# A change to a kernel

A Trainium2 kernel in raw Bass. Each change is traced through the code before it is run; then its result is given, and at the end why.

## The inputs

The reference program's inputs, by name, type and shape:

~~~text
x: float32 [32, 128, 128]
ctx_768: float32 [32, 128, 96]
mask_BxS2_bk0: bool [32, 128]
L0_attn_Wq: float32 [128, 128]
L0_attn_bq: float32 [128]
L0_attn_Wk: float32 [128, 128]
L0_attn_bk: float32 [128]
L0_attn_Wv: float32 [128, 128]
L0_attn_bv: float32 [128]
L0_attn_Wo: float32 [128, 128]
L0_attn_bo: float32 [128]
L0_xattn_Wq: float32 [128, 128]
L0_xattn_bq: float32 [128]
L0_xattn_Wk: float32 [96, 128]
L0_xattn_bk: float32 [128]
L0_xattn_Wv: float32 [96, 128]
L0_xattn_bv: float32 [128]
L0_xattn_Wo: float32 [128, 128]
L0_xattn_bo: float32 [128]
L0_ffn_router_w: float32 [128, 8]
L0_ffn_router_b: float32 [8]
L0_ffn_routed_w1: float32 [8, 128, 64]
L0_ffn_routed_w3: float32 [8, 128, 64]
L0_ffn_routed_w2: float32 [8, 64, 128]
L0_ffn_shared_w1: float32 [2, 128, 64]
L0_ffn_shared_w3: float32 [2, 128, 64]
L0_ffn_shared_w2: float32 [2, 64, 128]
L1_attn_W_attn: float32 [128, 384]
L1_attn_b_attn: float32 [384]
L1_attn_W_proj: float32 [128, 128]
L1_attn_b_proj: float32 [128]
L1_xattn_ln_x_g: float32 [96]
L1_xattn_ln_x_b: float32 [96]
L1_xattn_ln_l_g: float32 [128]
L1_xattn_ln_l_b: float32 [128]
L1_xattn_qn_g: float32 [64]
L1_xattn_kn_g: float32 [64]
L1_xattn_Wq: float32 [128, 128]
L1_xattn_Wkv: float32 [256, 96]
L1_xattn_Wlkv: float32 [256, 128]
L1_xattn_Wo: float32 [128, 128]
L1_xattn_bo: float32 [128]
L1_ffn_router_w: float32 [128, 8]
L1_ffn_router_b: float32 [8]
L1_ffn_w1: float32 [8, 128, 512]
L1_ffn_b1: float32 [8, 512]
L1_ffn_w2: float32 [8, 512, 128]
L1_ffn_b2: float32 [8, 128]
~~~

## The kernel

This version passes the check below. Parts that the changes do not touch are left out, as marked.

~~~python
from contextlib import ExitStack
import math
import numpy as np
import concourse.bass as bass
from concourse import mybir
F32, F32R, U8, I32 = mybir.dt.float32, mybir.dt.float32r, mybir.dt.uint8, mybir.dt.int32
ACT, ALU, AX = mybir.ActivationFunctionType, mybir.AluOpType, mybir.AxisListType
P = 128
B, D, DC = 32, 128, 96
H, DH = 16, 8
GB = 4
NG = B // GB
GT = GB * P
# ... lines 14 to 23 left out
TB = 2
TT = TB * P
MOST = B * P // TT
N_TILES = 2 * B * P // TT + E1 - 1
ROW = P + 2
BLANKS = 4
N_ROUTED = -(-((E1 - 1) * B * P + N_TILES * TT) // (P * BLANKS)) * P * BLANKS
NOWHERE = 1 << 20
AW = ["q", "q2", "k", "k2", "v", "o"]
ATT = {"self": 0, "cross": 1, "causal": 2}
N_WEIGHTS = 3 * len(AW) * P
COL_LATENT = 3 * 4
COL_V0 = COL_LATENT + 6
COL_RELU = COL_V0 + 1
# ... lines 38 to 45 left out
C_ID, C_ONES, C_MASK = 0, P, 5 * P
# ... lines 47 to 61 left out
C_TILE_ROW = C_TILE + N_TILES
C_HOME = C_TILE_ROW + N_TILES
N_CONST = C_HOME + 2 * B
PHASE_SEMS = 70
def phase_semaphores(nc, ctx, phase, kind):
    numbers = sorted(nc.free_semaphores)[-2 * PHASE_SEMS:]
    own, other = (numbers[i * PHASE_SEMS:(i + 1) * PHASE_SEMS] for i in (phase % 2, 1 - phase % 2))
    free = iter(own)
    def sem(name):
        return ctx.enter_context(nc.semaphore(f"{kind}_{name}", num=next(free)))
    return sem, range(other[0], other[-1] + 1)
# ... lines 73 to 78 left out
        block = ctx.enter_context(nc.Block())
        consts_in, weights_in, rows_in, x_in = sem("consts_in"), sem("weights_in"), sem("rows_in"), sem("x_in")
        split, ones_zero, blank_made = sem("weights_hi_done"), sem("ones_zero"), sem("blank_made")
        turned = sem("weights_turned")
        @block.sync
        def _(sp):
            def load_group(sp, G, done):
                sp.dma_start(sb["x"][:, G * GT:(G + 1) * GT].rearrange("p (b d) -> p b d", d=D),
                             x[G * GB:(G + 1) * GB].rearrange("b p d -> p b d")).then_inc(done, 16)
            sp.dma_start(staged[:, :], consts[:, 0:N_CONST_R]).then_inc(consts_in, 16)
            load_group(sp, 0, x_in)
            sp.dma_start(staged_w[:, :], weights).then_inc(weights_in, 16)
            load_group(sp, 1, x_in)
            for G in range(2, NG):
                load_group(sp, G, ready["x"])
            for name, tile, src in later:
                sp.dma_start(sb[tile][:, :], src).then_inc(ready[name], 16)
            sp.wait_ge(blank_made, 2)
            sp.dma_start(routed.rearrange("(p n r) c -> p n (r c)", p=P, r=BLANKS),
                         sb["blank"][:, :, :].rearrange("p r c -> p (r c)").unsqueeze(1)
                         .broadcast_to([P, N_ROUTED // (P * BLANKS), BLANKS * ROW])).then_inc(ready["blank"], 16)
            sp.wait_ge(x_in, 32)
        @block.gpsimd
        def _(pool):
            pool.memset(sb["head_ones"][:, :, :], 0.0).then_inc(ones_zero, 1)
            pool.memset(sb["blank"][:, :, :], 0.0).then_inc(blank_made, 1)
            pool.wait_ge(blank_made, 1)
            pool.memset(sb["blank"][:, :, P].bitcast(I32), NOWHERE).then_inc(blank_made, 1)
            for m in sb["maxes"]:
                pool.memset(m[:, :], 0.0)
            for v in sb["v"]:
                pool.memset(v[:, :, :, :], 0.0)
            pool.wait_ge(ones_zero, 1)
            for j in range(U):
                pool.memset(sb["head_ones"][:, j, DH * j:DH * (j + 1)], 1.0)
        @block.scalar
        def _(act):
            act.dma_start(sb["const"][:, :], consts[:, N_CONST_R:N_CONST]).then_inc(rows_in, 16)
            act.dma_start(sb["cols"][:, :], cols).then_inc(rows_in, 16)
            act.dma_start(sb["rows"][:, :], rows).then_inc(rows_in, 16)
            w_out = weights.rearrange("p (a n c) -> p a n c", n=len(AW), c=P)[:, :, AW.index("o"), :]
            act.dma_start(sb["w_out"][:, :].rearrange("p (a c) -> p a c", c=P), w_out).then_inc(rows_in, 16)
            act.wait_ge(consts_in, 16)
            act.activation(sb["const_r"][:, :], staged[:, :], ACT.Copy)
            act.activation(sb["ident"][:, :], staged[:, C_ID:C_ID + P], ACT.Copy)
# ... lines 124 to 144 left out
            dve.tensor_copy(sb["w_hi"][:, :], staged_w[:, :]).then_inc(split, 1)
            dve.tensor_copy(sb["rows_hi"][:, :], sb["rows"][:, 0:N_ROWS_R]).then_inc(split, 1)
            dve.wait_ge(split, 2)
            dve.tensor_tensor(sb["w_lo"][:, :], staged_w[:, :], sb["w_hi"][:, :].bitcast(F32), ALU.subtract)
# ... lines 149 to 175 left out
def attention(nc, phase, kinds, sb, bank, context=None, x_ready=None):
    NBT, NGT = len(kinds) * B, len(kinds) * NG
    scale = float(DH) ** -0.5
    KEY, QUERY = 0, 1
    def kind(n):
        return kinds[n // B]
    def of_group(G):
        return kinds[G // NG]
    def weight(G, name, rows=P):
# ... lines 185 to 199 left out
    def x_group(G, tile="x"):
        return sb[tile][:, G % NG * GT:(G % NG + 1) * GT]
    S, T = bank[:, 0:2 * GT], bank[:, 2 * GT:6 * GT]
    OM, PB = bank[:, 6 * GT:7 * GT], bank[:, 7 * GT:8 * GT]
# ... lines 204 to 227 left out
    PIECES = ("k", "k2", "q", "q2", "v")
    pb_uses = count("PE", ("y", "x", "c") + PIECES)
# ... lines 230 to 232 left out
    with ExitStack() as ctx:
        def buf(name, shape, dt=F32):
            return ctx.enter_context(nc.sbuf_tensor(f"{kinds[0]}_{name}", shape, dt))
        sem, used_before = phase_semaphores(nc, ctx, phase, kinds[0])
# ... lines 237 to 263 left out
        pb_read = sem("pb_read")
        max_done, clipped = sem("max_done"), sem("clipped")
        recip_done, heads_done, x_kept = sem("recip_done"), sem("heads_done"), sem("x_kept")
        power_done, var_done, rstd_made, rstd_done = (sem("power_done"), sem("var_done"), sem("rstd_made"),
# ... lines 268 to 274 stand in the diff
        def rows_of(u):
            return slice(32 * u, 32 * u + 32)
        def batch_cols(n):
            return slice((n % GB) * P, (n % GB + 1) * P)
# ... lines 279 to 281 left out
        def _(pe):
            def split_matmul(out, l, r):
                pe.matmul(out, l[0], r[0], start=True, stop=False)
                pe.matmul(out, l[0], r[1], start=False, stop=False)
                return pe.matmul(out, l[1], r[0], start=False, stop=True)
# ... lines 287 to 417 left out
        def _(act):
# ... lines 419 to 446 left out
            def layernorm(G):
# ... lines 448 to 450 left out
                for b in range(GB):
                    op = act.activation(xn[:, b, :], x_of(GB * G + b), ACT.Identity,
                                        scale=rstd[:, b:b + 1], bias=shift_ln[:, b:b + 1])
                op.then_inc(xn_done, 1)
            def round_inputs(G):
                act.wait_ge(x_transposed, G + 1)
                act.activation(x_hi[:, :], PB, ACT.Copy).then_inc(x_hi_done, 1)
            def round_context(G):
                act.wait_ge(c_transposed, G - G0 + 1)
                act.activation(c_hi[:, :], PB[0:DC, :], ACT.Copy).then_inc(c_hi_done, 1)
            for step, i in steps("ACT"):
# ... lines 462 to 467 left out
                elif step in ("kh", "qh"):
                    hi_of(i, "kq".index(step[0]))
                elif step == "xh":
                    round_inputs(i)
                elif step == "ch":
# ... lines 473 to 478 stand in the diff
                dve.wait_ge(scored, 2 * n + pair + 1)
# ... lines 480 to 482 left out
                dve.tensor_reduce(out.rearrange("p j u -> p u j"), S.rearrange("p (u j k) -> p u j k", u=2, j=U),
                                  AX.X, ALU.max, negate=True).then_inc(max_done, 1)
            def clip_scores(n, pair):
                dve.wait_ge(keyed, 2 * (n - B0) + pair + 1)
                t = T[:, 2 * pair * GT:(2 * pair + 2) * GT]
                dve.tensor_scalar(t, t, CLAMP / scale, -CLAMP / scale, ALU.min, ALU.max).then_inc(clipped, 1)
# ... lines 489 to 514 left out
            def moments(G):
                if of_group(G) == "self" and G >= 2:
                    dve.wait_ge(x_ready, 16 * (NG - 2))
                if G >= NG:
                    dve.wait_ge(pb_read, pb_uses["y", GB * (G - NG) + GB - 1])
# ... lines 520 to 528 left out
            def input_lo(G):
                dve.wait_ge(x_hi_done, G + 1)
                dve.tensor_tensor(x_lo[:, :], PB, x_hi[:, :].bitcast(F32), ALU.subtract).then_inc(pb_read, 1)
# ... lines 532 to 538 stand in the diff
                dve.wait_ge(lo_done, remainders[("kl", "ql")[i], G])
                c = 2 * (G % NG) + i
                dve.tensor_reduce(sb["lo_sums"][:, c:c + 1], kq_lo[i][G % 2][:, :].bitcast(F32),
                                  AX.X, ALU.add).then_inc(lo_summed, 1)
# ... lines 543 to 548 stand in the diff
                    clip_scores(i, int(step[1]))
# ... lines 550 to 570 left out
        def _(pool):
            def reciprocal_deviation(G):
# ... lines 573 to 582 left out
                pool.wait_ge(rstd_made, G + 1)
# ... lines 584 to 591 stand in the diff
                last = max(pb_uses["kq"[i], G], pb_uses[("k2", "q2")[i], G])
                pool.wait_ge(pb_read, last)
# ... lines 594 to 596 left out
                pool.tensor_tensor(full[i][:, :], by_cos[i][:, :, :].rearrange("p b t -> p (b t)"),
                                   by_sin[i][:, :, :].rearrange("p b t -> p (b t)"), ALU.add).then_inc(full_done, 1)
            def lo_of(G, i):
                pool.wait_ge(hi_done, rounded[("kh", "qh")[i], G])
                if G > 1:
                    pool.wait_ge(shifted, 2 * (GB * G - GB))
                    if of_group(G - 2) == "cross":
                        pool.wait_ge(lo_summed, sums[("ks", "qs")[i], G - 2])
                pool.tensor_tensor(kq_lo[i][G % 2][:, :], full[i][:, :], kq_hi[i][G % 2][:, :].bitcast(F32),
                                   ALU.subtract).then_inc(lo_done, 1)
# ... lines 607 to 628 left out
            pool.sem_clear(used_before)
            pool.memset(power[:, :], -0.5).then_inc(power_done, 1)
            pool.wait_ge(power_done, 1)
            for step, i in steps("POOL"):
# ... lines 633 to 640 left out
                elif step in ("kl", "ql"):
                    lo_of(i, "kq".index(step[0]))
                elif step == "rs":
# ... lines 644 to 732 stand in the diff
    H1, H3, GATE, YT, TR, LG = ps[0:2], ps[2:4], ps[4], ps[5], ps[6], ps[7]
    cr = sb["const_r"]
# ... lines 735 to 740 stand in the diff
        def buf(name, shape, dt=F32):
            return ctx.enter_context(nc.sbuf_tensor(f"ffn0_{name}", shape, dt))
        sem, used_before = phase_semaphores(nc, ctx, phase, "ffn0")
        raw = sb["raw_ffn0"]
        w_hi, w_lo = buf("w_hi", [P, WU + E0], F32R), buf("w_lo", [P, WU + E0], F32R)
# ... lines 746 to 758 left out
        g_parts = [buf(f"g_parts{i}", [2 * E0, GT], F32R) for i in range(2)]
        silu = [buf(f"silu{i}", [P, GT]) for i in range(2)]
        gate = [buf(f"gate{i}", [P, GT]) for i in range(2)]
# ... lines 762 to 767 stand in the diff
        y_summed, y_back = sem("y_summed"), sem("y_back")
        x_hi_done, x_lo_done, e_done, g_done = sem("x_hi_done"), sem("x_lo_done"), sem("e_done"), sem("g_done")
        silu_done, gate_copied, y_copied = sem("silu_done"), sem("gate_copied"), sem("y_copied")
        stats_done, mean_done, shift_done, xn_done = sem("stats_done"), sem("mean_done"), sem("shift_done"), sem("xn_done")
        routed, x_added = sem("routed"), sem("x_added")
        product_done, gated, shared_done = sem("product_done"), sem("gated"), sem("shared_done")
        constants, var_done, rstd_done, passed = sem("constants"), sem("var_done"), sem("rstd_done"), sem("passed")
# ... lines 775 to 789 stand in the diff
            return hidden[k % 2] if k < NB - 1 else hidden[2]
        @block.tensor
        def _(pe):
            def split_matmul(out, l, r, start=True, stop=True):
                pe.matmul(out, l[0], r[0], start=start, stop=False)
                pe.matmul(out, l[0], r[1], start=False, stop=False)
                return pe.matmul(out, l[1], r[0], start=False, stop=stop)
            def weight(c, width=P):
                return w_hi[:, c:c + width], w_lo[:, c:c + width]
            def xs(n, cols=slice(0, GT)):
                return x_hi[n % 2][:, cols], x_lo[n % 2][:, cols]
            def up(it, n, k):
# ... lines 802 to 807 stand in the diff
                if i - 1 > 0:
                    pe.wait_ge(product_done, it * (2 * NB) + (i - 1))
                split_matmul(H3[i % 2][:, :], weight((NB + k) * P), xs(n)).then_inc(h3_made, 1)
# ... lines 811 to 816 stand in the diff
                pe.matmul(GATE[:, :], sel, g_parts[n % 2][:, :], start=True, stop=True).then_inc(gate_spread, 1)
# ... lines 818 to 827 left out
            def transpose_x(it, n):
                pe.wait_ge(xn_done, it * 2 + (n + 1))
                if n - 2 > 0:
# ... lines 831 to 841 stand in the diff
                    mm = split_matmul(LG[:, b * E0:(b + 1) * E0], xs(n, slice(b * P, (b + 1) * P)), weight(WU, E0))
                mm.then_inc(logits_made, 1)
            def transpose_gates(it, n):
                pe.wait_ge(routed, it * (2 * RS) + (RS * (n + 1)))
                for b in range(GB):
                    mm = pe.transpose(LG[0:2 * E0, b * P:(b + 1) * P], gate_parts[:, b, :].bitcast(F32), sb["ident"][:, :])
                mm.then_inc(g_transposed, 1)
# ... lines 849 to 854 stand in the diff
                    mm = pe.transpose(TR[:, b * P:(b + 1) * P], y[:, b * P:(b + 1) * P], sb["ident"][:, :])
                mm.then_inc(y_back, 1)
            def slot(it, n):
                if there(it, n + 1) and not there(it, n):
                    transpose_x(it, n + 1)
                for k in range(NB):
                    if there(it, n):
                        up(it, n, k)
                        if k < NB - 1:
                            spread_gate(it, n, k)
                    if k == 0 and there(it, n) and there(it, n + 1):
                        transpose_x(it, n + 1)
                    if k >= 2 and there(it, n):
                        down(it, n, k - 2)
                    elif k < 2 and there(it, n - 1):
# ... lines 870 to 880 stand in the diff
            def copy(out, src, done):
                act.activation(out, src, ACT.Copy).then_inc(done, 1)
            def make_silu(it, n, k):
# ... lines 884 to 887 left out
                act.activation(silu[i % 2][:, :], H1[i % 2][:, :], ACT.Silu).then_inc(silu_done, 1)
# ... lines 889 to 894 left out
            def normalise(it, G):
# ... lines 896 to 898 left out
                for b in range(GB):
# ... lines 900 to 905 stand in the diff
                        input_hi(it, n + 1)
                    if there(it, n):
                        make_silu(it, n, k)
                        if k < NB - 1:
                            copy_gate(it, n, k)
                    if k == 0 and there(it, n) and there(it, n + 1):
                        input_hi(it, n + 1)
                    if k == 1 and there(it, n - 1):
                        act.wait_ge(y_summed, it * (2 * NB) + (NB * n))
# ... lines 915 to 920 stand in the diff
                        act.wait_ge(g_transposed, it * 2 + (n + 2))
                        if n - 1 >= 0:
                            act.wait_ge(gate_spread, it * (2 * NB - 2) + ((NB - 1) * n))
                        copy(g_parts[(n + 1) % 2][:, :], LG[0:2 * E0, :], g_done)
            def input_hi(it, n):
                act.wait_ge(x_transposed, it * 2 + (n + 1))
# ... lines 927 to 935 stand in the diff
            def make_product(it, n, k):
# ... lines 937 to 948 left out
                dve.tensor_tensor(out[:, :], silu[i % 2][:, :], H3[i % 2][:, :], ALU.mult).then_inc(product_done, 1)
            def by_expert(x):
                return x.unsqueeze(2).broadcast_to([P, GB, E0])
            def route(it, n, steps):
                base = RS * n
                for s in steps:
# ... lines 955 to 991 left out
                    elif s == 17:
                        op = dve.tensor_tensor(gates[:, :, :], shares[:, 0, :, :], shares[:, 1, :, :], ALU.add)
                    elif s == 18:
                        op = dve.tensor_copy(gate_parts[:, :, 0:E0], gates[:, :, :])
                    else:
# ... lines 997 to 1003 stand in the diff
                    dve.wait_ge(shift_done, it * 2 + G)
# ... lines 1005 to 1016 left out
            def input_lo(it, n):
# ... lines 1018 to 1023 stand in the diff
                        input_lo(it, n + 1)
                    if there(it, n):
                        make_product(it, n, k)
# ... lines 1027 to 1033 stand in the diff
                        route(it, n + 1, range(7, 13))
                    if k == 2 and there(it, n + 2):
                        shift(it, n + 2)
                    if k == 3 and there(it, n + 1):
                        route(it, n + 1, range(13, RS))
                    if k == NB - 1 and there(it, n - 1):
                        dve.wait_ge(y_back, it * 2 + n)
# ... lines 1041 to 1049 stand in the diff
            def gate_hidden(it, n, k):
# ... lines 1051 to 1069 left out
            def second_exp(it, n):
                pool.wait_ge(routed, it * (2 * RS) + (RS * n + 13))
# ... lines 1072 to 1086 stand in the diff
            run(pool, slot)
def relu_experts(nc, phase, sb, ps, w, routed, returned, out):
    X = sb["x"]
    HT, YT, TI, TO = ps[0:2], ps[2:4], ps[4], ps[5]
    tile_src, tile_w, tile_b = sb["tile_src"], sb["tile_w"], sb["tile_b"]
    NX, NY, NW = 8, 4, 4
    with ExitStack() as ctx:
        def buf(name, shape, dt=F32):
            return ctx.enter_context(nc.sbuf_tensor(f"relu_{name}", shape, dt))
        sem, used_before = phase_semaphores(nc, ctx, phase, "relu")
        w_tile = [buf(f"w_tile{i}", [P, 2 * F1]) for i in range(NW)]
        slots = [buf(f"slots{i}", [P, TB, ROW]) for i in range(NX)]
        back = [buf(f"back{k}", [P, B * D]) for k in range(2)]
# ... lines 1100 to 1106 left out
        s_done = sem("s_done")
# ... lines 1108 to 1116 stand in the diff
            def transpose_in(t):
# ... lines 1118 to 1162 left out
        def _(act):
            def rectify(t, c, r):
# ... lines 1165 to 1168 left out
                act.activation(hidden[i % C1][:, :], HT[i % 2][:, 0:TT], ACT.Relu,
                               bias=sb["cols"][:, bass.ds(r + (COL_RELU + c), 1)]).then_inc(hidden_done, 1)
            def add_bias(t, r):
# ... lines 1172 to 1174 left out
                act.activation(y_t[t % 2][:, :], YT[t % 2][:, 0:TT], ACT.Identity,
                               bias=sb["cols"][:, bass.ds(r + (COL_RELU + C1), 1)]).then_inc(y_t_done, 1)
            r_before = None
            for t in range(N_TILES):
                r = act.value_load(tile_b[0:1, t:t + 1], min_val=0, max_val=(E1 - 1) * (C1 + 1))
                for c in range(C1):
                    rectify(t, c, r)
                    if c == 1 and t > 0:
# ... lines 1183 to 1188 stand in the diff
                dve.wait_ge(transposed, t + 1)
# ... lines 1190 to 1192 left out
            def weigh(t):
                dve.wait_ge(y_back, t + 1)
                if t >= NY:
                    dve.wait_ge(y_sent[t % NY], 16 * TB * (t // NY))
# ... lines 1197 to 1205 left out
            weigh(N_TILES - 1)
# ... lines 1207 to 1213 stand in the diff
                        .then_inc(x_added, 1)
        @block.gpsimd
        def _(pool):
            def send(t):
                pool.wait_ge(y_done, t + 1)
                for b in range(TB):
                    pool.indirect_dma_start(
                        returned[:, :], bass.IndirectOffsetOnAxis(ap=slots[t % NX][:, b, P:P + 1].bitcast(I32), axis=0),
                        y[t % NY][:, b, :], None, bounds_check=2 * B * P - 1, oob_is_err=False).then_inc(y_sent[t % NY], 16)
            pool.sem_clear(used_before)
            for t in range(N_TILES):
                send(t)
        @block.sync
        def _(sp):
            for t in range(N_TILES):
                at = sp.value_load(tile_w[0:1, t:t + 1], min_val=0, max_val=(E1 - 1) * P)
                if t >= NW:
                    sp.wait_ge(y_summed, C1 * (t - NW + 1))
                sp.dma_start(w_tile[t % NW][:, :], w[bass.ds(at, P), :]).then_inc(w_in[t % NW], 16)
                row = sp.value_load(tile_src[0:1, t:t + 1], min_val=0, max_val=N_ROUTED - TT)
                if t >= NX:
                    before = t - NX
                    sp.wait_ge(y_sent[before % NY], 16 * TB * (before // NY + 1))
                sp.dma_start(slots[t % NX][:, :, :], routed[bass.ds(row, TT), :].rearrange("(b p) r -> p b r", p=P))\
# ... lines 1238 to 1252 stand in the diff
    X = sb["x"]
    TR, PL, PC, KT, S, T, O, M = ps
    cr, cols = sb["const_r"], sb["cols"]
    ident, ident_r = sb["ident"][:, :], cr[:, C_ID:C_ID + P]
# ... lines 1257 to 1262 left out
    PB = 2 * GB
# ... lines 1264 to 1299 left out
        def buf(name, shape, dt=F32):
            return ctx.enter_context(nc.sbuf_tensor(f"latent_{name}", shape, dt))
        sem, used_before = phase_semaphores(nc, ctx, phase, "latent")
        raw = sb["raw_xattn1"]
        w_hi, w_lo = buf("w_hi", [P, 5 * P], F32R), buf("w_lo", [P, 5 * P], F32R)
        wo = raw[:, 5 * P:6 * P]
# ... lines 1306 to 1333 left out
        rows = [buf(f"rows{i}", [P, 2, GB, ROW]) for i in range(4)]
# ... lines 1335 to 1340 left out
        base, ranked, chosen = buf("base", [P, E1]), buf("ranked", [P, PB, E1]), buf("chosen", [P, 2, PB, E1])
# ... lines 1342 to 1363 left out
        neg_max_done, x_added = sem("neg_max_done"), sem("x_added")
# ... lines 1365 to 1367 left out
        ctx_loaded, passed = sem("ctx_loaded"), sem("passed")
# ... lines 1369 to 1377 left out
        block = ctx.enter_context(nc.Block())
# ... lines 1379 to 1407 left out
            def split_matmul(out, l, r, start=True, stop=True):
                pe.matmul(out, l[0], r[0], start=start, stop=False)
                pe.matmul(out, l[0], r[1], start=False, stop=False)
                return pe.matmul(out, l[1], r[0], start=False, stop=stop)
# ... lines 1412 to 1847 left out
            for step, i in steps("DVE"):
# ... lines 1849 to 1928 left out
        def _(sp):
            for G in range(NG):
                if G > 0:
                    sp.wait_ge(c_normal, G)
                sp.dma_start(ctx_in[:, :, :], t["ctx_768"][G * GB:(G + 1) * GB, :, :].rearrange("b p d -> p b d"))\
                    .then_inc(ctx_loaded, 16)
            for i in range(4):
                sp.wait_ge(scattered[i], SENT * len(range(i, NG, 4)))
def decoder(nc, t, out):
    with ExitStack() as ctx:
        def buf(name, shape, dt=F32):
            return ctx.enter_context(nc.sbuf_tensor(name, shape, dt))
        def sem(name):
            return ctx.enter_context(nc.semaphore(name))
        sb = {
            "x": buf("x_all", [P, B * D]),
            "const_r": buf("const_r", [P, N_CONST_R], F32R),
            "ident": buf("ident", [P, P]),
            "const": buf("const", [P, N_CONST - N_CONST_R]),
            "cols": buf("cols", [P, N_COLS]),
# ... lines 1949 to 1955 left out
        bank = ctx.enter_context(nc.psum_tensor("bank", [P, 8 * GT], F32))[:, :]
        ps = [bank[:, i * GT:(i + 1) * GT] for i in range(8)]
        ready = {name: sem(f"{name}_weights_in") for name in ("x", "blank", "ffn0", "xattn1")}
        routed = nc.dram_tensor("routed", (N_ROUTED, ROW), F32, kind="Internal").ap()
        returned = nc.dram_tensor("returned", (2 * B * P, D), F32, kind="Internal").ap()
        sb["blank"] = buf("blank", [P, BLANKS, ROW])
        with ExitStack() as early:
            def buf(name, shape, dt=F32):
                return early.enter_context(nc.sbuf_tensor(name, shape, dt))
# ... lines 1965 to 1973 left out
            load_setup(nc, t["x"], t["weights"], t["cols"], t["rows"], t["consts"],
                       [("ffn0", "raw_ffn0", t["w_ffn0"]), ("xattn1", "raw_xattn1", t["w_xattn1"]),
                        ("xattn1", "mask_by_row", t["mask_by_row"]), ("xattn1", "mask_by_col", t["mask_by_col"])],
                       sb, sem, ready, routed)
            with ExitStack() as kept:
# ... lines 1979 to 1992 stand in the diff
    c[:, C_ID:C_ID + P] = eye
# ... lines 1994 to 2004 left out
    c[:, C_DESCEND:C_DESCEND + E1] = E1 - np.arange(E1)
    c[:, C_FILL:C_FILL + MOST] = TT * np.arange(MOST)
# ... lines 2007 to 2013 stand in the diff
    hidden = np.triu(np.ones((P, P), np.float32), 1) * np.float32(MASKED)
# ... lines 2015 to 2017 left out
        for part in range(parts):
# ... lines 2019 to 2037 left out
    rows_of = lambda v: np.broadcast_to(v, (P, len(v)))
    pad = lambda w: np.concatenate([w, np.zeros((P - len(w),) + w.shape[1:], w.dtype)])
    wq, wk, wv, wo = (i["L0_attn_" + n].T for n in ("Wq", "Wk", "Wv", "Wo"))
    bq, bk = i["L0_attn_bq"], i["L0_attn_bk"]
    w = [wq, wq[:, half], wk, wk[:, half], wv, wo]
    cols = [bq, bq[half], bk, bk[half]]
# ... lines 2044 to 2059 left out
    rows = bo + [xa["bo"]] + bv + [i["L0_ffn_router_b"], i["L1_ffn_router_b"]]
# ... lines 2061 to 2064 left out
    w_ffn1 = np.concatenate([i["L1_ffn_w1"], i["L1_ffn_w2"].reshape(E1, C1, P, D).transpose(0, 2, 1, 3).reshape(E1, P, F1)],
                            2).reshape(E1 * P, 2 * F1)
# ... lines 2067 to 2095 left out
~~~

## The check

Each version is built for the chip and then run in the instruction-level simulator with its race detector on. The run must end, and the outputs must be finite and agree with the reference within bounds. A version can fail by a data race, a semaphore race, a deadlock, NaN or inf, wrong values, a read of memory that it has not written, or a refusal by the build. The simulator fills memory that was never written with NaN and refuses most reads of bytes that still belong to an earlier tile.

## Change 1, to the kernel above

~~~diff
--- before.py
+++ after.py
@@ -268,7 +268,7 @@
                                                       sem("rstd_done"))
         full_done, lo_done, k_masked, q_masked = sem("full_done"), sem("lo_done"), sem("k_masked"), sem("q_masked")
         max_clipped, biased, lo_summed = sem("max_clipped"), sem("biased"), sem("lo_summed")
-        ctx_loaded = sem("ctx_loaded")
+        ctx_loaded, keys_summed, keys_rounded = sem("ctx_loaded"), sem("keys_summed"), sem("keys_rounded")
         block = ctx.enter_context(nc.Block())
         B0 = kinds.index("cross") * B if "cross" in kinds else NBT
         G0 = B0 // GB
@@ -473,6 +473,9 @@
                     round_context(i)
                 elif step == "ln":
                     layernorm(i)
+            if "cross" in kinds:
+                act.wait_ge(keys_summed, NG)
+                act.activation(sb["key_hi"][:, :], sb["key_sums"][:, :], ACT.Copy).then_inc(keys_rounded, 1)
         @block.vector
         def _(dve):
             def head_max(n, pair):
@@ -532,7 +535,7 @@
             def context_sums(G):
                 dve.wait_ge(c_hi_done, G - G0 + 1)
                 dve.tensor_reduce(sb["key_sums"][:, G % NG * GB:(G % NG + 1) * GB],
-                                  PB[0:DC, :].rearrange("p (b k) -> p b k", k=P), AX.X, ALU.add)
+                                  PB[0:DC, :].rearrange("p (b k) -> p b k", k=P), AX.X, ALU.add).then_inc(keys_summed, 1)
             def context_lo(G):
                 dve.tensor_tensor(c_lo[:, :], PB[0:DC, :], c_hi[:, :].bitcast(F32), ALU.subtract).then_inc(pb_read, 1)
             def sum_lo(G, i):
@@ -543,6 +546,8 @@
             def add_output(n):
                 dve.wait_ge(out_projected, n + 1)
                 dve.wait_ge(biased, n // GB + 1)
+                if kind(n) == "cross":
+                    dve.wait_ge(x_kept, 16 * (n // GB - G0 + 1))
                 dve.tensor_tensor(x_of(n), PB[:, 0:P], x_of(n), ALU.add).then_inc(pb_read, 1)
             for step, i in steps("DVE"):
                 if step in ("x0", "x1"):
@@ -584,8 +589,6 @@
                 pool.tensor_tensor(shift_ln[:, :], shift_ln[:, :], rstd[:, :], ALU.mult).then_inc(rstd_done, 1)
             def add_bias(G):
                 pool.wait_ge(xn_done, G + 1)
-                if of_group(G) == "cross":
-                    pool.wait_ge(x_kept, 16 * (G - G0 + 1))
                 x = x_group(G)
                 pool.tensor_tensor(x, x, rows(G, 0).unsqueeze(1).broadcast_to([P, GB, P]), ALU.add).then_inc(biased, 1)
             def turned(G, i):
@@ -644,89 +647,27 @@
                     reciprocal_deviation(i)
                 elif step == "bo":
                     add_bias(i)
+            if "cross" in kinds:
+                pool.wait_ge(keys_rounded, 1)
+                pool.tensor_tensor(sb["key_lo"][:, :], sb["key_sums"][:, :], sb["key_hi"][:, :].bitcast(F32), ALU.subtract)
+                pool.wait_ge(lo_summed, 2 * NG)
+                pool.tensor_scalar(sb["zeros"][:, :], sb["lo_sums"][:, :], 0.0, None, ALU.mult)
         if "cross" in kinds:
             @block.sync
             def _(sp):
                 for G in range(NG):
-                    if G0:
-                        sp.wait_ge(pb_read, pb_uses["y", B0 - B + GB * G + GB - 1])
-                    sp.dma_start(x_group(G, "x_before"), x_group(G)).then_inc(x_kept, 16)
                     if G > 0:
                         sp.wait_ge(c_transposed, G)
                     sp.dma_start(ctx_in[:, :, :], context[G * GB:(G + 1) * GB, :, :].rearrange("b p d -> p b d"))\
                         .then_inc(ctx_loaded, 16)
-def uniform_guard(nc, phase, sb, ps):
-    a = ATT["cross"]
-    wv, wo = (slice((a * len(AW) + AW.index(n)) * P, (a * len(AW) + AW.index(n) + 1) * P) for n in "vo")
-    with ExitStack() as ctx:
-        def buf(name, shape, dt=F32):
-            return ctx.enter_context(nc.sbuf_tensor(f"guard_{name}", shape, dt))
-        sem, used_before = phase_semaphores(nc, ctx, phase, "guard")
-        key_hi, key_lo = buf("key_hi", [DC, B], F32R), buf("key_lo", [DC, B], F32R)
-        zeros, bad, ones, flag = buf("zeros", [P, 2 * NG]), buf("bad", [P, 1]), buf("ones", [P, P]), ps[0][:, 256:257].bitcast(I32)
-        found = buf("found", [P, 1])
-        v_mean, v_hi, v_lo = buf("v_mean", [P, B]), buf("v_hi", [P, B], F32R), buf("v_lo", [P, B], F32R)
-        y = buf("y", [B, D])
-        steps, ones_set, means_made, mean_copied = sem("steps"), sem("ones_set"), sem("means_made"), sem("mean_copied")
-        y_made, y_spread, y_added = sem("y_made"), sem("y_spread"), sem("y_added")
-        block = ctx.enter_context(nc.Block())
-        @block.gpsimd
-        def _(pool):
-            pool.sem_clear(used_before)
-            pool.memset(ones[:, :], 1.0).then_inc(ones_set, 1)
-        @block.vector
-        def _(dve):
-            dve.tensor_copy(key_hi[:, :], sb["key_sums"][:, :]).then_inc(steps, 1)
-            dve.tensor_scalar(zeros[:, :], sb["lo_sums"][:, :], 0.0, None, ALU.mult).then_inc(steps, 1)
-            dve.wait_ge(steps, 2)
-            dve.tensor_tensor(key_lo[:, :], sb["key_sums"][:, :], key_hi[:, :].bitcast(F32), ALU.subtract)\
-                .then_inc(steps, 1)
-            dve.tensor_reduce(bad[:, :], zeros[:, :], AX.X, ALU.add).then_inc(steps, 1)
-            dve.wait_ge(means_made, 1)
-            dve.tensor_copy(found[:, :], ps[1][:, 0:1]).then_inc(steps, 1)
-            dve.wait_ge(mean_copied, 2)
-            dve.tensor_tensor(v_lo[:, :], v_mean[:, :], v_hi[:, :].bitcast(F32), ALU.subtract).then_inc(steps, 1)
-            dve.wait_ge(steps, 6)
-            dve.tensor_tensor(flag[:, :], found[:, :], found[:, :], ALU.not_equal).then_inc(steps, 1)
-            dve.wait_ge(y_made, 1)
-            dve.tensor_tensor(y[:, :], ps[2][0:B, 0:D], sb["rows"][0:B, a * P:(a + 1) * P], ALU.add)\
-                .then_inc(steps, 1)
-            for g in range(NG):
-                dve.wait_ge(y_spread, g + 1)
-                cols = slice(g * GT, (g + 1) * GT)
-                dve.tensor_tensor(sb["x_before"][:, cols], ps[1 + g % 7][:, :], sb["x_before"][:, cols], ALU.add)\
-                    .then_inc(y_added, 1)
-            dve.wait_ge(steps, 8)
-            dve.wait_ge(y_added, NG)
-            dve.copy_predicated(sb["x"][:, :], flag.broadcast_to([P, B * D]), sb["x_before"][:, :])
-        @block.tensor
-        def _(pe):
-            def split_matmul(out, l, r):
-                pe.matmul(out, l[0], r[0], start=True, stop=False)
-                pe.matmul(out, l[0], r[1], start=False, stop=False)
-                return pe.matmul(out, l[1], r[0], start=False, stop=True)
-            pe.wait_ge(ones_set, 1)
-            pe.wait_ge(steps, 4)
-            split_matmul(ps[0][:, 0:B], (sb["w_hi"][0:DC, wv], sb["w_lo"][0:DC, wv]), (key_hi[:, :], key_lo[:, :]))
-            pe.matmul(ps[1][:, 0:1], ones[:, :], bad[:, :], start=True, stop=True).then_inc(means_made, 1)
-            pe.wait_ge(steps, 6)
-            split_matmul(ps[2][0:B, 0:D], (v_hi[:, :], v_lo[:, :]), (sb["w_hi"][:, wo], sb["w_lo"][:, wo]))\
-                .then_inc(y_made, 1)
-            pe.wait_ge(steps, 8)
-            for b in range(B):
-                if b == 7 * GB:
-                    pe.wait_ge(y_added, 1)
-                mm = pe.matmul(ps[1 + (b // GB) % 7][:, (b % GB) * P:(b % GB + 1) * P],
-                               sb["ident"][0:B, b:b + 1].broadcast_to([B, P]), y[:, :], start=True, stop=True)
-                if b % GB == GB - 1:
-                    mm.then_inc(y_spread, 1)
-        @block.scalar
-        def _(act):
-            act.wait_ge(means_made, 1)
-            act.activation(v_mean[:, :], ps[0][:, 0:B], ACT.Identity, scale=1.0 / P,
-                           bias=sb["cols"][:, COL_V0:COL_V0 + 1]).then_inc(mean_copied, 1)
-            act.wait_ge(mean_copied, 1)
-            act.activation(v_hi[:, :], v_mean[:, :], ACT.Copy).then_inc(mean_copied, 1)
+                    if G > 0:
+                        sp.wait_ge(biased, G0 + G)
+                        if G > 1:
+                            sp.wait_ge(x_kept, 16 * (G - 1))
+                        sp.dma_start(x_group(G - 1, "x_before"), x_group(G - 1)).then_inc(x_kept, 16)
+                sp.wait_ge(biased, G0 + NG)
+                sp.wait_ge(x_kept, 16 * (NG - 1))
+                sp.dma_start(x_group(NG - 1, "x_before"), x_group(NG - 1)).then_inc(x_kept, 16)
 def gated_experts(nc, phase, sb, ps, ready):
     NB = E0 // 2 + 1
     X = sb["x"]
@@ -735,6 +676,9 @@
     table = lambda c, n: sb["const"][:, c - N_CONST_R:c - N_CONST_R + n]
     first_wins = table(C_DESCEND, E0).unsqueeze(1).broadcast_to([P, GB, E0])
     router_b = sb["rows"][:, R_ROUTER0:R_ROUTER0 + E0]
+    wv = (ATT["cross"] * len(AW) + AW.index("v")) * P
+    w_out = sb["w_out"][:, ATT["cross"] * P:(ATT["cross"] + 1) * P]
+    EARLY = [YT, GATE, H1[1], H3[1]]
     WU = 2 * NB * P
     NH = 3
     with ExitStack() as ctx:
@@ -762,6 +706,12 @@
         product = [buf(f"product{i}", [P, GT]) for i in range(2)]
         hidden = [buf(f"hidden{i}", [P, GT]) for i in range(NH)]
         y = buf("y", [P, GT])
+        v_mean, ones, flag = buf("v_mean", [P, B]), buf("ones", [P, P]), buf("flag", [P, 1], I32)
+        found, y_mean = buf("found", [P, 1]), [buf(f"y_mean{i}", [P, GT]) for i in range(2)]
+        ones_set, mean_made, mean_copied, bad_spread = (sem("ones_set"), sem("mean_made"), sem("mean_copied"),
+                                                        sem("bad_spread"))
+        flagged, y_spread, y_mean_read, y_added, chosen = (sem("flagged"), sem("y_spread"), sem("y_mean_read"),
+                                                           sem("y_added"), sem("chosen"))
         split, split_lo = sem("weights_hi_done"), sem("weights_lo_done")
         x_transposed, logits_made, g_transposed = sem("x_transposed"), sem("logits_made"), sem("g_transposed")
         h1_made, h3_made, gate_spread = sem("h1_made"), sem("h3_made"), sem("gate_spread")
@@ -775,15 +725,10 @@
         RS = 20
         block = ctx.enter_context(nc.Block())
         def run(engine, slot):
-            for n in range(-2, 2):
-                slot(0, n)
-            with engine.Fori(0, 2) as it:
-                for n in range(2, 4):
-                    slot(it, n)
-            for n in range(6, NG + 1):
+            for n in range(-2, NG + 1):
                 slot(0, n)
         def there(it, G):
-            return not isinstance(it, int) or 0 <= G < NG
+            return 0 <= G < NG
         def columns(it, G, b=0, width=GT):
             return X[:, bass.ds(it * (2 * GT) + G * GT + b * P, width)]
         def hidden_of(n, k):
@@ -802,6 +747,9 @@
                 i = NB * n + k
                 if k == 0:
                     pe.wait_ge(x_lo_done, it * 2 + (n + 1))
+                if i == 0:
+                    pe.wait_ge(y_mean_read, 4)
+                    pe.wait_ge(flagged, 1)
                 if i - 1 > 0:
                     pe.wait_ge(silu_done, it * (2 * NB) + (i - 1))
                 split_matmul(H1[i % 2][:, :], weight(k * P), xs(n)).then_inc(h1_made, 1)
@@ -811,6 +759,8 @@
             def spread_gate(it, n, k):
                 if k == 0:
                     pe.wait_ge(g_done, it * 2 + (n + 1))
+                if n == 0 and k == 0:
+                    pe.wait_ge(y_mean_read, 4)
                 if (NB - 1) * n + k > 0:
                     pe.wait_ge(gate_copied, it * (2 * NB - 2) + ((NB - 1) * n + k))
                 sel = cr[0:2 * E0, C_PAIR + k * P:C_PAIR + (k + 1) * P]
@@ -831,11 +781,31 @@
                     pe.wait_ge(x_added, it * 2 + (n - 2))
                 if n > 0:
                     pe.wait_ge(x_lo_done, it * 2 + n)
+                if n - 2 >= 0:
+                    pe.wait_ge(y_mean_read, min(n + 3, NG))
                 for b in range(GB):
                     mm = pe.transpose(TR[:, b * P:(b + 1) * P], xn[:, b, :], sb["ident"][:, :])
                 mm.then_inc(x_transposed, 1)
+            def mean_of_values():
+                pe.wait_ge(ones_set, 1)
+                pe.matmul(H3[0][:, 0:2 * NG], ones[:, :], sb["zeros"][:, :], start=True, stop=True).then_inc(bad_spread, 1)
+                split_matmul(H1[0][:, 0:B], (sb["w_hi"][0:DC, wv:wv + P], sb["w_lo"][0:DC, wv:wv + P]),
+                             (sb["key_hi"][:, :], sb["key_lo"][:, :])).then_inc(mean_made, 1)
+            def spread_mean(G):
+                if G == 0:
+                    pe.wait_ge(mean_copied, 1)
+                if G >= len(EARLY):
+                    pe.wait_ge(x_lo_done, G - 2)
+                out = EARLY[G] if G < len(EARLY) else TR
+                for b in range(GB):
+                    n = GB * G + b
+                    mm = pe.matmul(out[:, b * P:(b + 1) * P], v_mean[:, n:n + 1].broadcast_to([P, P]), w_out,
+                                   start=True, stop=True)
+                mm.then_inc(y_spread, 1)
             def make_logits(it, n):
                 pe.wait_ge(x_lo_done, it * 2 + (n + 1))
+                if n == 0:
+                    pe.wait_ge(split_lo, 1)
                 if n > 0:
                     pe.wait_ge(g_done, it * 2 + n)
                 for b in range(GB):
@@ -849,6 +819,7 @@
             def transpose_back(it, n):
                 pe.wait_ge(y_copied, it * 2 + (n + 1))
                 pe.wait_ge(x_lo_done, it * 2 + min(n + 3, NG))
+                pe.wait_ge(y_mean_read, min(n + 6, NG))
                 if n > 0:
                     pe.wait_ge(x_added, it * 2 + n)
                 for b in range(GB):
@@ -870,11 +841,15 @@
                         down(it, n - 1, NB + k - 2)
                     if k == 1 and there(it, n + 1):
                         make_logits(it, n + 1)
+                    if k == 2 and n >= 0 and there(it, n + 4):
+                        spread_mean(n + 4)
                     if k == 3 and there(it, n - 1):
                         transpose_back(it, n - 1)
                     if k == NB - 1 and there(it, n + 1):
                         transpose_gates(it, n + 1)
-            pe.wait_ge(split_lo, 1)
+            mean_of_values()
+            for G in range(len(EARLY)):
+                spread_mean(G)
             run(pe, slot)
         @block.scalar
         def _(act):
@@ -900,6 +875,11 @@
                     op = act.activation(xn[:, b, :], columns(it, G, b, P), ACT.Identity, bias=shift_ln[:, b:b + 1],
                                         scale=rstd[:, b:b + 1])
                 op.then_inc(xn_done, 1)
+            def keep_mean(G):
+                act.wait_ge(y_spread, G + 1)
+                if G >= 4:
+                    act.wait_ge(y_added, G - 1)
+                copy(y_mean[G % 2][:, :], (EARLY[G] if G < len(EARLY) else TR)[:, :], y_mean_read)
             def slot(it, n):
                 for k in range(NB):
                     if k == 0 and not there(it, n) and there(it, n + 1):
@@ -915,6 +895,8 @@
                         if n - 1 > 0:
                             act.wait_ge(y_back, it * 2 + (n - 1))
                         copy(y[:, :], YT[:, :], y_copied)
+                    if k == 2 and n >= 0 and there(it, n + 4):
+                        keep_mean(n + 4)
                     if k == 3 and there(it, n + 2):
                         normalise(it, n + 2)
                     if k == NB - 1 and there(it, n + 1):
@@ -927,9 +909,14 @@
                 if n - 1 > 0:
                     act.wait_ge(h3_made, it * (2 * NB) + NB * (n - 1))
                 copy(x_hi[n % 2][:, :], TR[:, :], x_hi_done)
+            act.wait_ge(mean_made, 1)
+            act.activation(v_mean[:, :], H1[0][:, 0:B], ACT.Identity, scale=1.0 / P, bias=sb["cols"][:, COL_V0:COL_V0 + 1])\
+                .then_inc(mean_copied, 1)
             act.wait_ge(ready["ffn0"], 16)
             copy(w_hi[:, 0:WU], raw[:, 0:WU], split)
             copy(w_hi[:, WU:], raw[:, 3 * NB * P:], split)
+            keep_mean(2)
+            keep_mean(3)
             run(act, slot)
         @block.vector
         def _(dve):
@@ -997,7 +984,18 @@
                         op = dve.tensor_tensor(gate_parts[:, :, E0:2 * E0], gates[:, :, :],
                                                gate_parts[:, :, 0:E0].bitcast(F32), ALU.subtract)
                     op.then_inc(routed, 1)
+            def choose(G):
+                columns_of = slice(G * GT, (G + 1) * GT)
+                before = sb["x_before"][:, columns_of]
+                if G < 2:
+                    dve.wait_ge(y_spread, G + 1)
+                    dve.tensor_tensor(before, EARLY[G][:, :], before, ALU.add).then_inc(y_mean_read, 1)
+                    dve.wait_ge(y_mean_read, G + 1)
+                else:
+                    dve.wait_ge(y_added, G - 1)
+                dve.copy_predicated(X[:, columns_of], flag[:, :].broadcast_to([P, GT]), before).then_inc(chosen, 1)
             def moments(it, G):
+                dve.wait_ge(chosen, G + 1)
                 if G > 0:
                     dve.wait_ge(mean_done, it * (2 * GB) + (GB * G))
                     dve.wait_ge(rstd_done, it * 2 + G)
@@ -1018,6 +1016,11 @@
                 dve.wait_ge(x_hi_done, it * 2 + (n + 1))
                 dve.tensor_tensor(x_lo[n % 2][:, :], TR[:, :], x_hi[n % 2][:, :].bitcast(F32), ALU.subtract)\
                     .then_inc(x_lo_done, 1)
+            def split_weights():
+                dve.wait_ge(split, 2)
+                dve.tensor_tensor(w_lo[:, 0:WU], raw[:, 0:WU], w_hi[:, 0:WU].bitcast(F32), ALU.subtract)
+                dve.tensor_tensor(w_lo[:, WU:], raw[:, 3 * NB * P:], w_hi[:, WU:].bitcast(F32), ALU.subtract)\
+                    .then_inc(split_lo, 1)
             def slot(it, n):
                 for k in range(NB):
                     if k == 0 and not there(it, n) and there(it, n + 1):
@@ -1027,7 +1030,10 @@
                     if k == 0 and there(it, n) and there(it, n + 1):
                         input_lo(it, n + 1)
                     if k == 0 and there(it, n + 2):
+                        choose(n + 2)
                         moments(it, n + 2)
+                    if k == 0 and n == -2:
+                        split_weights()
                     if k == 1 and there(it, n + 1):
                         route(it, n + 1, range(0, 7))
                     if k == 2 and there(it, n + 1):
@@ -1041,9 +1047,11 @@
                         dve.wait_ge(xn_done, it * 2 + n)
                         x = columns(it, n - 1)
                         dve.tensor_tensor(x, TR[:, :], x, ALU.add).then_inc(x_added, 1)
-            dve.wait_ge(split, 2)
-            dve.tensor_tensor(w_lo[:, 0:WU], raw[:, 0:WU], w_hi[:, 0:WU].bitcast(F32), ALU.subtract)
-            dve.tensor_tensor(w_lo[:, WU:], raw[:, 3 * NB * P:], w_hi[:, WU:].bitcast(F32), ALU.subtract).then_inc(split_lo, 1)
+            dve.wait_ge(bad_spread, 1)
+            dve.tensor_reduce(found[:, :], H3[0][:, 0:2 * NG], AX.X, ALU.add).then_inc(flagged, 1)
+            dve.wait_ge(flagged, 1)
+            dve.tensor_tensor(flag[:, :], found[:, :], found[:, :], ALU.not_equal).then_inc(flagged, 1)
+            dve.wait_ge(flagged, 2)
             run(dve, slot)
         @block.gpsimd
         def _(pool):
@@ -1072,15 +1080,25 @@
                 if n > 0:
                     pool.wait_ge(e_done, it * 2 + n)
                 pool.tensor_tensor(e_second[:, :], euler[:, :], behind[:, :], ALU.pow).then_inc(e_done, 1)
+            def add_mean(G):
+                pool.wait_ge(y_mean_read, G + 1)
+                before = sb["x_before"][:, G * GT:(G + 1) * GT]
+                pool.tensor_tensor(before, before, y_mean[G % 2][:, :], ALU.add).then_inc(y_added, 1)
             def slot(it, n):
                 for k in range(NB):
+                    if k == 3 and n >= 0 and there(it, n + 4):
+                        add_mean(n + 4)
                     if k >= 1 and there(it, n):
                         gate_hidden(it, n, k - 1)
                     if k == 1 and there(it, n + 2):
                         reciprocal_deviation(it, n + 2)
                     if k == 2 and there(it, n + 1):
                         second_exp(it, n + 1)
+                    if k == 1 and n == -2:
+                        add_mean(2)
+                        add_mean(3)
             pool.sem_clear(used_before)
+            pool.memset(ones[:, :], 1.0).then_inc(ones_set, 1)
             pool.memset(power[:, :], -0.5).then_inc(constants, 1)
             pool.memset(euler[:, :], math.e).then_inc(constants, 1)
             pool.wait_ge(constants, 2)
@@ -1108,9 +1126,18 @@
         hidden_made, hidden_done = sem("hidden_made"), sem("hidden_done")
         y_summed, y_t_done, y_back, y_done = sem("y_summed"), sem("y_t_done"), sem("y_back"), sem("y_done")
         y_sent = [sem(f"y_sent{i}") for i in range(NY)]
-        back_in, x_added, stored = [sem(f"back_in{i}") for i in range(NG)], sem("x_added"), sem("stored")
+        back_in, x_added, stored = [sem(f"back_in{i}") for i in range(NG // 2)], sem("x_added"), sem("stored")
         def group(G):
             return X[:, G * GT:(G + 1) * GT]
+        def load_back(queue, k):
+            rows = returned[k * B * P:(k + 1) * B * P, :].rearrange("(p b) d -> p (b d)", p=P)
+            for H in range(NG // 2):
+                part = slice(2 * H * GT, 2 * (H + 1) * GT)
+                queue.dma_start(back[k][:, part], rows[:, part]).then_inc(back_in[H], 16)
+        def store(queue, G):
+            queue.wait_ge(x_added, 2 * (G + 1))
+            queue.dma_start(out[G * GB:(G + 1) * GB].rearrange("b p d -> p b d"),
+                            group(G).rearrange("p (b d) -> p b d", d=D)).then_inc(stored, 16)
         block = ctx.enter_context(nc.Block())
         @block.tensor
         def _(pe):
@@ -1183,6 +1210,11 @@
                         add_bias(t - 1, r_before)
                 r_before = r
             add_bias(N_TILES - 1, r_before)
+            for i in range(NY):
+                act.wait_ge(y_sent[i], 16 * TB * len(range(i, N_TILES, NY)))
+            load_back(act, 1)
+            for G in range(1, NG, 2):
+                store(act, G)
         @block.vector
         def _(dve):
             def keep_slots(t):
@@ -1207,7 +1239,7 @@
             for G in range(NG):
                 for k in range(2):
                     if k == 0:
-                        dve.wait_ge(back_in[G], 32)
+                        dve.wait_ge(back_in[G // 2], 32)
                     else:
                         dve.wait_ge(x_added, 2 * G + 1)
                     dve.tensor_tensor(group(G), group(G), back[k][:, G * GT:(G + 1) * GT], ALU.add)\
@@ -1238,15 +1270,9 @@
                     .then_inc(slots_in[t % NX], 16)
             for i in range(NY):
                 sp.wait_ge(y_sent[i], 16 * TB * len(range(i, N_TILES, NY)))
-            for G in range(NG):
-                for k in range(2):
-                    rows_of = slice(k * B * P + G * GT, k * B * P + (G + 1) * GT)
-                    sp.dma_start(back[k][:, G * GT:(G + 1) * GT].rearrange("p (b d) -> p b d", d=P),
-                                 returned[rows_of, :].rearrange("(b p) d -> p b d", p=P)).then_inc(back_in[G], 16)
-            for G in range(NG):
-                sp.wait_ge(x_added, 2 * (G + 1))
-                sp.dma_start(out[G * GB:(G + 1) * GB].rearrange("b p d -> p b d"),
-                             group(G).rearrange("p (b d) -> p b d", d=D)).then_inc(stored, 16)
+            load_back(sp, 0)
+            for G in range(0, NG, 2):
+                store(sp, G)
             sp.wait_ge(stored, 16 * NG)
 def latent_attention(nc, phase, sb, ps, t, ready, routed):
     kc, HL, DL = DC, 2, D // 2
@@ -1979,14 +2005,16 @@
                 sb["x_before"] = kept.enter_context(nc.sbuf_tensor("x_before", [P, B * D], F32))
                 sb["key_sums"] = kept.enter_context(nc.sbuf_tensor("key_sums", [DC, B], F32))
                 sb["lo_sums"] = kept.enter_context(nc.sbuf_tensor("lo_sums", [P, 2 * NG], F32))
+                sb["zeros"] = kept.enter_context(nc.sbuf_tensor("zeros", [P, 2 * NG], F32))
+                for part in ("key_hi", "key_lo"):
+                    sb[part] = kept.enter_context(nc.sbuf_tensor(part, [DC, B], F32R))
                 attention(nc, 0, ("self", "cross"), sb, bank, t["ctx_768"], ready["x"])
-                uniform_guard(nc, 1, sb, ps)
-            gated_experts(nc, 2, sb, ps, ready)
-            attention(nc, 3, ("causal",), sb, bank)
+                gated_experts(nc, 1, sb, ps, ready)
+            attention(nc, 2, ("causal",), sb, bank)
         for name in ("tile_src", "tile_w", "tile_b"):
             sb[name] = ctx.enter_context(nc.sbuf_tensor(name, [P, N_TILES], I32))
-        latent_attention(nc, 4, sb, ps, t, ready, routed)
-        relu_experts(nc, 5, sb, ps, t["w_ffn1"], routed, returned, out)
+        latent_attention(nc, 3, sb, ps, t, ready, routed)
+        relu_experts(nc, 4, sb, ps, t["w_ffn1"], routed, returned, out)
 def shape_constants():
     c = np.zeros((P, N_CONST), np.float32)
     eye = np.eye(P, dtype=np.float32)
@@ -2007,7 +2035,7 @@
     c[:, C_REGION:C_REGION + E1] = B * P * np.arange(E1)
     c[:, C_TILE:C_TILE + N_TILES] = np.arange(N_TILES)
     c[:, C_TILE_ROW:C_TILE_ROW + N_TILES] = TT * np.arange(N_TILES) - B * P
-    c[:, C_HOME:C_HOME + 2 * B] = P * np.arange(2 * B)[None, :] + np.arange(P)[:, None]
+    c[:, C_HOME:C_HOME + 2 * B] = (P * B * np.arange(2)[:, None] + np.arange(B)[None, :]).reshape(1, -1) + B * np.arange(P)[:, None]
     for k in range(E0 // 2):
         c[[2 * k, E0 + 2 * k], C_PAIR + k * P:C_PAIR + k * P + P // 2] = 1.0
         c[[2 * k + 1, E0 + 2 * k + 1], C_PAIR + k * P + P // 2:C_PAIR + (k + 1) * P] = 1.0
~~~

### Trace

1. The hunks.
- `attention` semaphores: adds `keys_summed`, `keys_rounded`.
- `attention` ACT tail: rounds `key_sums` into `key_hi`.
- `attention` DVE: `context_sums` increments `keys_summed`; `add_output` waits on `x_kept` for cross groups.
- `attention` Pool: `add_bias` loses the `x_kept` wait; the tail makes `key_lo` and `zeros`.
- `attention` SP: `x_before` is copied after the bias, one group behind the context load. `uniform_guard` is removed.
- `gated_experts` setup: `wv`, `w_out`, `EARLY`, `v_mean`, `ones`, `flag`, `found`, two `y_mean` slots, nine semaphores; the `Fori` is unrolled.
- `gated_experts` PE: waits on `y_mean_read` and `flagged`, `mean_of_values`, `spread_mean`; `split_lo` wait moved.
- `gated_experts` ACT: `keep_mean`, `v_mean`.
- `gated_experts` DVE: `choose`, `flag`, and `split_weights` moved into slot -2.
- `gated_experts` Pool: `add_mean`, memset of `ones`.
- `relu_experts`: `back_in` goes to NG/2 semaphores, with loads and stores on two queues. `C_HOME` is permuted.
- `decoder`: `zeros`, `key_hi`, `key_lo` are kept; phases are renumbered 0 to 4.

2. Attention key tail. `key_sums` is written by eight reductions, each incrementing `keys_summed`; ACT waits for NG = 8. Pool waits `keys_rounded` 1 before `key_lo`, and `lo_summed` 2 * 8 = 16 before `zeros`. The operands are all SBUF, so Pool's lack of PSUM access does not matter. These closings hold on the printed waits.

3. `x_before`. Could the copy see x after the output was added? The copy of group 0 waits `biased` G0 + 1, and `add_output` for that group waits `x_kept` 16. Copy 1 is issued after `x_kept` 16, copy 2 after 32, copy 7 after 112. Only one such DMA is therefore in flight, which respects the DMA page's warning about sharing a semaphore. The bias now sits inside `x_before`, so the later mean row needs none. Could SP block the pipeline? Context load 2 is issued only after `biased` G0 + 1; whether the step table needs context 2 before that bias stands in left-out lines, so nothing is claimed.

4. `mean_of_values`. `ones` is set by Pool after its clear, and PE waits `ones_set` 1. The flag sum goes to `H3[0]` (bank 2) and the value mean to `H1[0]` (bank 0). DVE reads bank 2 after `bad_spread`; ACT reads bank 0 after `mean_made`. Block 0 of `up` waits `flagged` 1, and PE passed `mean_copied` 1 in `spread_mean(0)`, so neither bank is rewritten early. The matmul of broadcast `v_mean[:, n:n + 1]` with `w_out` gives row n's projection on all 128 partitions, one bank per group.

5. `EARLY` banks are YT 5, GATE 4, `H1[1]` 1, `H3[1]` 3. PE's first `up` waits `y_mean_read` 4. The four increments are DVE's for groups 0 and 1 and ACT's for groups 2 and 3. A fifth needs `y_spread` 5, which comes from `spread_mean(4)` in slot 0 after `up(0,0)`. So the value 4 means all four reads finished, and banks 1, 3, 4 and 5 are free.

6. Smaller values of `y_mean_read`: can another engine's increment meet DVE's wait? `choose(0)` does the add with `.then_inc(y_mean_read, 1)`, then `dve.wait_ge(y_mean_read, G + 1)`, value 1. ACT's `keep_mean(2)` waits only `y_spread` 3 and increments the same semaphore; no printed wait puts it after DVE's add. If it comes first, DVE's wait passes while its add may be in flight, and `copy_predicated` reads `before`. The Trainium skill's VectorE page says the DRAIN does not make a same-engine read-after-write safe. This is a possible semaphore race. It depends on schedule: ACT first runs a long copy into `w_hi`, so DVE normally increments first.

7. `y_added` counting. Only `add_mean` increments it, starting at group 2:
- `add_mean(2)` brings it to 1.
- `add_mean(3)` brings it to 2.
- `add_mean(4)` brings it to 3.
`choose(2)` waits `G - 1` = 1 and `choose(3)` waits 2, so G - 1 means "group G has been added".

8. Is `keep_mean`'s wait then the right one? It reads `if G >= 4: act.wait_ge(y_added, G - 1)` and then copies into `y_mean[G % 2]`. For G = 4 the slot is `y_mean[0]`, last read by `add_mean(2)`, which leaves `y_added` at 1. The wait asks for 3, which is `add_mean(4)` itself.

9. Follow `add_mean(4)`. It begins `pool.wait_ge(y_mean_read, G + 1)`, value 5. Increments so far are DVE two and ACT two, in total 4. DVE's `choose` increments it only for G < 2, so the fifth comes solely from `keep_mean(4)`'s copy. ACT waits for Pool's third `y_added`; Pool waits for ACT's fifth `y_mean_read`.

10. Is that code reached? `run` calls slots -2 to 8. In slot 0 at k == 2, `n >= 0 and there(it, n + 4)` is true since 4 < 8, and ACT calls `keep_mean(4)`. PE's `spread_mean(4)` waits `x_lo_done` 2, which comes from inputs 0 and 1, already issued before it, so `y_spread` can reach 5 and the ACT stops at the second wait. Pool reaches `add_mean(4)` at k == 3 of slot 0 and stops there. ACT's queue is in order, so nothing behind the wait can release it. PE then lacks later SiLU outputs and DVE lacks later inputs. No printed increment breaks the cycle, and left-out older lines cannot use the newly named `y_added`.

11. Relu tail. `C_HOME` now gives k * 4096 + 32p + b, and `load_back` reads `(p b) d` in the same layout. Each `back_in` gets 16 from each of two queues and is waited at the full 32. Both queues wait for every `y_sent` total before loading. The stores wait `x_added` 2(G + 1); `stored` is waited at its full total. This closes.

12. Space and semaphore counts: `x_before` now lives through `gated_experts`, but the full list of buffers and semaphores is left out, so neither total can be formed.

13. Ranking. The shared count in step 6 is met earlier in the program, but needs an unlikely order of ACT and DVE to do harm, though a strict detector could report it. The cycle of steps 8 to 10 occurs on every schedule, at the first `keep_mean` inside the slots. The forecast is that the run stops with ACT waiting on `y_added` 3 and Pool on `y_mean_read` 5.

Verdict before the run: it deadlocks (chance of passing: 3 in 100).

### Result

The version failed with a semaphore race.

~~~text
SemaphoreRace: Activation (I-9580) increments semaphore 192:ffn0_y_mean_read from 1 to 2 and is not ordered after DVE (I-9931)'s wait for it >= 1, which can be met by DVE (I-9929) (incremented it to 1) and also by this update: on hardware the wait may pass after either.
~~~

## Trying a fix

Step 6 names it: I-9580 is likely `keep_mean(2)`'s copy, I-9929 `choose(0)`'s add, I-9931 a wait for 1. Ordering ACT after both adds would block `input_lo(0)`, so DVE needs its own semaphore and ACT counts from G - 1. Steps 8 to 10's `y_added` count becomes G - 3.

~~~diff
--- before.py
+++ after.py
@@ -711,4 +711,5 @@
         ones_set, mean_made, mean_copied, bad_spread = (sem("ones_set"), sem("mean_made"), sem("mean_copied"),
                                                         sem("bad_spread"))
+        early_added = sem("early_added")
         flagged, y_spread, y_mean_read, y_added, chosen = (sem("flagged"), sem("y_spread"), sem("y_mean_read"),
                                                            sem("y_added"), sem("chosen"))
@@ -749,5 +750,6 @@
                     pe.wait_ge(x_lo_done, it * 2 + (n + 1))
                 if i == 0:
-                    pe.wait_ge(y_mean_read, 4)
+                    pe.wait_ge(early_added, 2)
+                    pe.wait_ge(y_mean_read, 2)
                     pe.wait_ge(flagged, 1)
                 if i - 1 > 0:
@@ -761,5 +763,5 @@
                     pe.wait_ge(g_done, it * 2 + (n + 1))
                 if n == 0 and k == 0:
-                    pe.wait_ge(y_mean_read, 4)
+                    pe.wait_ge(early_added, 2)
                 if (NB - 1) * n + k > 0:
                     pe.wait_ge(gate_copied, it * (2 * NB - 2) + ((NB - 1) * n + k))
@@ -783,5 +785,5 @@
                     pe.wait_ge(x_lo_done, it * 2 + n)
                 if n - 2 >= 0:
-                    pe.wait_ge(y_mean_read, min(n + 3, NG))
+                    pe.wait_ge(y_mean_read, min(n + 1, NG - 2))
                 for b in range(GB):
                     mm = pe.transpose(TR[:, b * P:(b + 1) * P], xn[:, b, :], sb["ident"][:, :])
@@ -820,5 +822,5 @@
                 pe.wait_ge(y_copied, it * 2 + (n + 1))
                 pe.wait_ge(x_lo_done, it * 2 + min(n + 3, NG))
-                pe.wait_ge(y_mean_read, min(n + 6, NG))
+                pe.wait_ge(y_mean_read, min(n + 4, NG - 2))
                 if n > 0:
                     pe.wait_ge(x_added, it * 2 + n)
@@ -879,5 +881,5 @@
                 act.wait_ge(y_spread, G + 1)
                 if G >= 4:
-                    act.wait_ge(y_added, G - 1)
+                    act.wait_ge(y_added, G - 3)
                 copy(y_mean[G % 2][:, :], (EARLY[G] if G < len(EARLY) else TR)[:, :], y_mean_read)
             def slot(it, n):
@@ -990,6 +992,6 @@
                 if G < 2:
                     dve.wait_ge(y_spread, G + 1)
-                    dve.tensor_tensor(before, EARLY[G][:, :], before, ALU.add).then_inc(y_mean_read, 1)
-                    dve.wait_ge(y_mean_read, G + 1)
+                    dve.tensor_tensor(before, EARLY[G][:, :], before, ALU.add).then_inc(early_added, 1)
+                    dve.wait_ge(early_added, G + 1)
                 else:
                     dve.wait_ge(y_added, G - 1)
@@ -1082,5 +1084,5 @@
                 pool.tensor_tensor(e_second[:, :], euler[:, :], behind[:, :], ALU.pow).then_inc(e_done, 1)
             def add_mean(G):
-                pool.wait_ge(y_mean_read, G + 1)
+                pool.wait_ge(y_mean_read, G - 1)
                 before = sb["x_before"][:, G * GT:(G + 1) * GT]
                 pool.tensor_tensor(before, before, y_mean[G % 2][:, :], ALU.add).then_inc(y_added, 1)
~~~

Each of the two semaphores now has one incrementing engine, so no foreign increment can meet a wait. ACT's six copies end at NG - 2 = 6, the highest value PE or Pool waits for. `keep_mean(4)` waits for `add_mean(2)`, which breaks the cycle. The phase's printed semaphores rise from 39 to 40 against 70. The remaining risk is a further fault in phases that may not have run yet, such as the `relu_experts` tail. Chance of passing: 72 in 100.

The patched version passed the check.

The run confirms that the message is gone and that the new counts complete; the patched version was not run on a chip. It cures the race and, untested alone, the `y_added` cycle. Nothing of the change is given up; `spread_gate`'s wait only repeats `up`'s. "DVE needs its own semaphore" is too strong: both adds could also move to DVE's prologue, with ACT waiting for `y_mean_read` 2 before `keep_mean(2)` (not run).

## Why change 1 failed

By the checker's rule, an increment that a wait did not count but that could also meet it must be ordered after that wait, or after the increments that it counted; here it was neither. Before the change, `uniform_guard` had DVE alone increment `y_added`, so its total could not be met by another engine.

A chip is exposed too (not run). The VectorE page says DRAIN does not make a same-engine read-after-write safe, so `copy_predicated` may read stale `before`. Output changes only where `flag` is set.

The trace in hindsight. Step 6 found the reported pair, but said that DVE "normally increments first", and step 13 called the harmful order "unlikely" and ranked the race below the deadlock. The checker asks whether another increment could meet the wait: here DVE did increment first, and the race was still reported. The pair also lies in the prologue and slot -2, before `keep_mean(4)` in slot 0.

Step 6 examined only value 1. `choose(1)` follows `input_lo(0)`, which needs ACT's `x_hi_done`, and ACT issues that after `keep_mean(3)`. The count is then already 1 + 2 = 3, so the wait for 2 holds nothing back on any schedule.

Steps 7 to 10 recount correctly. That deadlock is real by the code, though no run showed it, because the race was reported first. In the patched version `keep_mean(4)` asks for `y_added` 1, and `add_mean(4)` for `y_mean_read` 3, which that copy supplies.

To carry over. When two engines increment one semaphore, check every intermediate threshold, not only the full total, for an increment from the other engine that is ordered neither after the wait nor after the increments that the wait counts. Rank such an early race ahead of a hang in a later slot.
